# State-space layer with norms and an FP4-quantised gated feed-forward block

A Trainium2 kernel in raw Bass, and a series of changes to it. Each change is traced through the code, then its result is given.

The kernel processes 64 tiles of 128 positions. In a setup phase PE transposes x from xRaw and ACT copies it into xT, the weights are quantised in wX and wM by Pool, ACT and DVE, then transposed and split into high and low F32R parts, and chunk states are chained into statesHi and statesLo. The tile phase reuses the columns of scratch for its working views: `run` emits two peeled rounds and a loop, in which each engine works on several tiles at different lags. PE forms the layer output in yb, the gate and up products in gu and the down projection, while ACT, DVE and Pool do the norms, the block quantisation and the splits, and the sync queue issues the DMAs. Semaphores raised for each tile and compared with `done(h, m)` or `done_dma(h, m)` order these steps across the engines.

## The kernel

This version passes the check below. Parts that the changes do not touch are left out, as marked.

~~~python
from contextlib import ExitStack
import concourse.bass as bass
from concourse import mybir
F32 = mybir.dt.float32
F32R = mybir.dt.float32r
ALU = mybir.AluOpType
ACT = mybir.ActivationFunctionType
AX_X = mybir.AxisListType.X
P = 128
CHUNK = 8
SUPER = 8
BLOCK = 16
LN_EPS = 1e-5
MAGIC = float(2 ** 22)
LEAST = 1.25 * MAGIC
MIN_SCALE = 1e-12
SIXTH = 1.0 / 6.0
SIXTH_UP = (1.0 + 2.0 ** -22) / 6.0
def ssm_fp4_ffn(nc, x, A, B, C, D, gamma, beta, w_gate, w_up, w_down, out):
    BATCH, SEQ, H = x.shape
    N = A.shape[0]
    FF = w_gate.shape[0]
    KH = H // P
    HALVES = BATCH * SEQ // (P * CHUNK)
    TILES = HALVES * CHUNK
    CHUNKS = BATCH * SEQ // CHUNK
    CPB = SEQ // CHUNK
    SPB = CPB // SUPER
    SUPERS = BATCH * SPB
    ROUNDS = SPB.bit_length() - 1
    LOG_C = CHUNK.bit_length() - 1
    LOG_S = SUPER.bit_length() - 1
    SQUARES = LOG_C + LOG_S + ROUNDS
    PAIRS = CHUNKS // 512
    BPP = BATCH // PAIRS
    HB = H // BLOCK
    FB = FF // BLOCK
    FH = FF // 2
    GU = 2 * FF
    KD = [0, 128, 256, 384, 512, 576]
    TWICE = KD[-2] + P - KD[-1]
    KDA = 3
    NKD = len(KD)
    assert CHUNK * N == P and SUPER == CHUNK and SUPERS == P and BATCH == 4
    assert H == 2 * P and FF == 704 and PAIRS == 2 and 2 * GU // P == 22
    WG_ROWS = GU // P
    W_COLS = WG_ROWS * H + KH * FF
    W_PIECES = [(0, 3 * H), (3 * H, 3 * H), (6 * H, 3 * H), (9 * H, 2 * H),
                (WG_ROWS * H, FF), (WG_ROWS * H + FF, FF)]
    W_GROUPS = [(0, "gu", 0, 2), (1, "gu", 2, 2), (1, "gu", 4, 2), (2, "gu", 6, 2), (2, "gu", 8, 1),
                (3, "gu", 9, 2), (4, "dA", 0, 0), (4, "dB", 0, 0), (5, "dA", 1, 0), (5, "dB", 1, 0)]
    STATES_AFTER = {11: 0, 19: 1}
    POWERS_FROM = 2
    GROUPS_FROM = max(STATES_AFTER)
    CHAIN_FROM = GROUPS_FROM + 2
    LINKS = ROUNDS + 4
    ABS_AFTER = {9: (0,), 11: (1, 2), 15: (3,), 19: (4, 5)}
    PART_FROM = 4 * (HALVES - KH)
    FILL_STATES = {-1: range(0, 4), 0: range(4, CHUNK)}
    FILL_CHAIN = {1: tuple(range(LINKS))}
    RING = 4
    with ExitStack() as ctx:
        def sb(name, shape, dt=F32):
            return ctx.enter_context(nc.sbuf_tensor(name, shape, dt))
        def bank(name):
            return ctx.enter_context(nc.psum_tensor(name, [P, 512], F32))
        def sem(name):
            return ctx.enter_context(nc.semaphore(name))
        ident = sb("ident", [P, P])
        neg_half = sb("neg_half", [P, 1])
        eps = sb("eps", [P, 1])
        gamma_b = sb("gamma_b", [P, H])
        beta_b = sb("beta_b", [P, H])
        dHi = sb("dHi", [P, KH, H], F32R)
        dLo = sb("dLo", [P, KH, H], F32R)
        cStack = sb("cStack", [3 * N, H], F32R)
        wguHi = sb("wguHi", [P, KH, GU], F32R)
        wguLo = sb("wguLo", [P, KH, GU], F32R)
        wdHi = sb("wdHi", [P, NKD, H], F32R)
        wdLo = sb("wdLo", [P, NKD, H], F32R)
        xT = sb("xT", [P, CHUNK, KH, CHUNKS])
        statesHi = sb("statesHi", [P, CHUNKS], F32R)
        statesLo = sb("statesLo", [P, CHUNKS], F32R)
        dRaw = sb("dRaw", [P, KH, H])
        cRaw = sb("cRaw", [P, KH, N])
# ... lines 86 to 91 left out
        sRev = sb("sRev", [N, 2 * SUPER, N])
        fLast = sb("fLast", [N, CHUNKS])
        carry = sb("carry", [N, BATCH, SPB + 1])
        enter = sb("enter", [P, SUPERS])
        scratch = sb("scratch", [P, 2 * W_COLS + 2 * CHUNK * H])
        wX = scratch[:, 0:W_COLS]
        wM = scratch[:, W_COLS:2 * W_COLS]
        xRaw = scratch[:, 2 * W_COLS:].rearrange("p (b k) -> p b k", b=2)
        wAm = sb("wAm", [P, 3, W_COLS // BLOCK])
        used = [0]
        def view(width):
            at = used[0]
            used[0] += width
            assert used[0] <= 2 * W_COLS + 2 * CHUNK * H
            return scratch[:, at:at + width]
        hx = view(2 * FF).rearrange("p (b k) -> p b k", b=2)
        hq = view(2 * FF).rearrange("p (b k) -> p b k", b=2)
        silu = view(2 * FF).rearrange("p (b k) -> p b k", b=2)
        x1 = view(CHUNK * H).rearrange("p (b k) -> p b k", b=CHUNK)
        xq = view(2 * H).rearrange("p (b k) -> p b k", b=2)
        xm = view(2 * H).rearrange("p (b k) -> p b k", b=2)
        x1p = view(RING * H).rearrange("p (b k) -> p b k", b=RING)
        xb = view(RING * H).rearrange("p (b k) -> p b k", b=RING)
        junk = view(H)
        xtHi = sb("xtHi", [P, 2, KH, P], F32R)
        xtLo = sb("xtLo", [P, 2, KH, P], F32R)
        htHi = sb("htHi", [P, 2, NKD, P], F32R)
        htLo = sb("htLo", [P, 2, NKD, P], F32R)
        xtTile = sb("xtTile", [P, RING, KH, P])
        stTile = sb("stTile", [3 * N, RING, P], F32R)
        tHi = sb("tHi", [P, 2, KH, P], F32R)
        tLo = sb("tLo", [P, 2, KH, P], F32R)
        qPad = htHi[:, :, 0:SUPER // 2, :].bitcast(F32)
        cHi = xtHi[0:N, 0, :, :].rearrange("p c k -> p (c k)")
        cLo = xtLo[0:N, 0, :, :].rearrange("p c k -> p (c k)")
        xTile = view(RING * H).rearrange("p (b k) -> p b k", b=RING)
        outTile = view(RING * H).rearrange("p (b k) -> p b k", b=RING)
        nr2t = sb("nr2t", [P, CHUNK]); nr3t = sb("nr3t", [P, CHUNK])
        ms1 = sb("ms1", [P, CHUNK]); ve1t = sb("ve1t", [P, CHUNK]); rs1 = sb("rs1", [P, CHUNK])
# ... lines 131 to 136 left out
        gu = ctx.enter_context(nc.psum_tensor("gu", [P, 3 * 512], F32))
        yb = bank("yb")
        turned = ctx.enter_context(nc.psum_tensor("turned", [P, 2 * 512], F32))
        grid = ctx.enter_context(nc.psum_tensor("grid", [P, 2 * 512], F32))
        GU_CUTS = [(0, 512), (512, 1024), (1024, GU)]
# ... lines 142 to 148 left out
        xtBank = [yb, gu[:, 1024:1536]]
        dBank = turned[:, 512:1024]
        cBank = turned[:, 0:512]
        wbanks = [turned[:, 0:512], grid[:, 512:1024], grid[:, 0:512]]
        fBank = [gu[:, 512:1024], turned[:, 512:1024]]
        chainBank = [gu[:, 0:512], grid[:, 0:512]]
        s_small = sem("s_small"); s_bcast = sem("s_bcast")
        s_wload = [sem(f"s_wload{q}") for q in range(4)]
        s_xload = [sem("s_xload0"), sem("s_xload1")]
        s_const = sem("s_const"); s_qpad0 = sem("s_qpad0"); s_qpad = sem("s_qpad"); s_cstack = sem("s_cstack")
        s_dT = sem("s_dT"); s_dDone = sem("s_dDone")
        s_pw = sem("s_pw"); s_pwc = sem("s_pwc"); s_g = sem("s_g"); s_gc = sem("s_gc")
        s_xt = sem("s_xt"); s_xtc = sem("s_xtc")
        s_loc = sem("s_loc"); s_last = sem("s_last"); s_wzero = sem("s_wzero")
        s_link = [sem("s_link0"), sem("s_link1")]; s_linkc = [sem("s_linkc0"), sem("s_linkc1")]
        s_st_ps = sem("s_st_ps"); s_sthi = sem("s_sthi"); s_states = sem("s_states")
        s_wam = sem("s_wam"); s_wxn = sem("s_wxn"); s_wm = sem("s_wm"); s_wg = sem("s_wg")
        s_wq = sem("s_wq"); s_wt = sem("s_wt"); s_whi = sem("s_whi"); s_wlo = sem("s_wlo")
        s_ld = [sem(f"s_ld{r}") for r in range(RING)]
        s_ldt = [sem(f"s_ldt{r}") for r in range(RING)]
        s_ldx = [sem(f"s_ldx{r}") for r in range(RING)]
        s_st = [sem(f"s_st{r}") for r in range(RING)]
        s_thi = sem("s_thi"); s_tlo = sem("s_tlo")
# ... lines 172 to 188 left out
        out_v = out.rearrange("b (h p t) d -> (b h) p t d", p=P, t=CHUNK)
        def blocks(ap):
            return ap.rearrange("p (b k) -> p b k", k=BLOCK)
        def each_block(ap, n):
            return ap.unsqueeze(2).to_broadcast([P, n, BLOCK])
        PEELED = 2
        def run(eng, ops, after={}):
            last = max(lag for _, lag in ops)
            def step(h, i, inside):
                for op, lag in ops:
                    if inside or 0 <= CHUNK * h + i - lag < TILES:
                        op(h, i - lag)
            for h in range(PEELED):
                for i in range(CHUNK):
                    step(h, i, False)
                    for extra in after.get(CHUNK * h + i, ()):
                        extra()
            with eng.Fori(PEELED, HALVES) as h:
                for i in range(CHUNK):
                    step(h, i, True)
            for i in range(last):
                step(HALVES, i, False)
        def done(h, m):
            return h * CHUNK + (m + 1)
        def done_dma(h, m):
            return h * (16 * CHUNK // RING) + 16 * (m // RING + 1)
        def w_target(g, low):
            _, what, k, n = W_GROUPS[g]
            src = wbanks[g % 3]
            if what == "gu":
                dst = (wguLo if low else wguHi)[:, :, k * P:(k + n) * P].rearrange("p c (r k) -> p r c k", k=P)
                return dst, src[:, 0:n * KH * P].rearrange("p (r c k) -> p r c k", r=n, c=KH)
            first = 0 if what == "dA" else KDA
            return ((wdLo if low else wdHi)[:, first:first + KDA, k * P:(k + 1) * P],
                    src[:, 0:KDA * P].rearrange("p (c k) -> p c k", k=P))
        def as_f32(ap):
            return ap.bitcast(F32)
        SPP = SUPERS // PAIRS
        def last_chunks(p, c):
            cols = fLast[:, p * SPP * SUPER:(p + 1) * SPP * SUPER]
            return cols.rearrange("p (b s c) -> p b s c", b=BPP, c=SUPER)[:, :, :, c]
        def by_batch(ap):
            return ap.rearrange("p (b s) -> p b s", b=BPP)
        block = ctx.enter_context(nc.Block())
        @block.sync
        def _(sp):
            def load_x(h):
                if h >= 2:
                    sp.wait_ge(s_xt, 4 * (h - 1))
                sp.dma_start(xRaw[:, h % 2, :], x_v[h].rearrange("p t d -> p (t d)")).then_inc(s_xload[h % 2], 16)
# ... lines 239 to 249 left out
            def gate_rows(a, b):
                return w_gate[a * P:b * P, :].rearrange("(r p) k -> p r k", p=P)
            sp.dma_start(wg[:, 0:rows3, :], gate_rows(0, rows3)).then_inc(s_wload[0], 16)
            sp.dma_start(wg[:, rows3:full, :], gate_rows(rows3, full)).then_inc(s_wload[1], 16)
            sp.dma_start(wg[0:part, full, :], w_gate[full * P:FF, :]).then_inc(s_wload[1], 16)
            sp.dma_start(wg[part:P, full, :], w_up[0:P - part, :]).then_inc(s_wload[1], 16)
            load_x(2)
            sp.dma_start(wg[:, full + 1:WG_ROWS, :],
                         w_up[P - part:FF, :].rearrange("(r p) k -> p r k", p=P)).then_inc(s_wload[2], 16)
            load_x(3)
            sp.dma_start(wX[:, WG_ROWS * H:].rearrange("p (r k) -> p r k", k=FF),
                         w_down.rearrange("(r p) k -> p r k", p=P)).then_inc(s_wload[3], 16)
            load_x(4)
            sp.dma_start(gamma_b[:, :], gamma.unsqueeze(0).to_broadcast([P, H])).then_inc(s_bcast, 16)
            sp.dma_start(beta_b[:, :], beta.unsqueeze(0).to_broadcast([P, H])).then_inc(s_bcast, 16)
            sp.wait_ge(s_dDone, 2)
            for q, part_ in enumerate((cHi, cLo, cHi)):
                sp.dma_start(as_f32(cStack[N * q:N * q + N, :]), as_f32(part_)).then_inc(s_cstack, 16)
            load_x(5)
            sp.wait_ge(s_qpad0, 1)
            sp.wait_ge(s_gc, KH)
            for c in range(SUPER):
                r = SUPER - 1 - c
                sp.dma_start(qPad[N * r:N * r + N, c // 4, c % 4, :],
                             qRev[:, 0:CHUNK, :].rearrange("p a n -> p (a n)")).then_inc(s_qpad, 16)
            for h in range(6, HALVES):
                load_x(h)
            def load_columns(h, m):
                j, r = m % CHUNK, m % RING
                cols = bass.ds((h + m // CHUNK) * P, P)
                sp.dma_start(xtTile[:, r, :, :], xT[:, j, :, cols]).then_inc(s_ldt[r], 16)
            def load_states(h, m):
                j, r = m % CHUNK, m % RING
                cols = bass.ds((h + m // CHUNK) * P, P)
                rows = slice(N * (CHUNK - 1 - j), N * (CHUNK - j))
                for q, part_ in enumerate((statesHi, statesHi, statesLo)):
                    sp.dma_start(as_f32(stTile[N * q:N * q + N, r, :]), as_f32(part_[rows, cols])).then_inc(s_ld[r], 16)
            sp.wait_ge(s_xtc, 4)
            for tile in range(RING):
# ... lines 289 to 291 left out
            sp.wait_ge(s_xt, 4 * HALVES)
            sp.wait_ge(s_wlo, len(W_GROUPS))
            def load(h, m):
                j, r = m % CHUNK, m % RING
# ... lines 296 to 305 left out
            def store(h, m):
                j, r = m % CHUNK, m % RING
                sp.wait_ge(s_out, done(h, m))
                sp.dma_start(out_v[h + m // CHUNK, :, j, :], outTile[:, r, :]).then_inc(s_st[r], 16)
# ... lines 310 to 313 left out
        def _(pool):
            nc.gpsimd.memset(ident[:, :], 0.0).then_inc(s_const, 1)
            nc.gpsimd.memset(neg_half[:, :], -0.5)
            nc.gpsimd.memset(eps[:, :], LN_EPS)
            nc.gpsimd.memset(gPad[:, :, P:], 0.0)
            nc.gpsimd.memset(carry[:, :, 0:1], 0.0)
            nc.gpsimd.memset(sRev[:, SUPER + 1:, :], 0.0)
            pool.wait_ge(s_const, 1)
            nc.gpsimd.affine_select(out=ident[:, :], in_=ident[:, :], compare_op=ALU.not_equal, fill=1.0,
                                    base=0, pattern=[[-1, P]], channel_multiplier=1).then_inc(s_const, 1)
            nc.gpsimd.memset(qPad, 0.0).then_inc(s_qpad0, 1)
            def w_norm(k):
                at, n = W_PIECES[k]
                b0, nb = at // BLOCK, n // BLOCK
                pool.wait_ge(s_wam, k + 1)
                nc.gpsimd.tensor_tensor(blocks(wX[:, at:at + n]), blocks(wX[:, at:at + n]),
                                        each_block(wAm[:, 0, b0:b0 + nb], nb), ALU.mult).then_inc(s_wxn, 1)
            def w_scale(k):
                at, n = W_PIECES[k]
                b0, nb = at // BLOCK, n // BLOCK
                pool.wait_ge(s_wg, k + 1)
                nc.gpsimd.tensor_tensor(blocks(wM[:, at:at + n]), blocks(wM[:, at:at + n]),
                                        each_block(wAm[:, 1, b0:b0 + nb], nb), ALU.mult).then_inc(s_wq, 1)
            for k in range(len(W_PIECES) + 1):
                if k < len(W_PIECES):
                    w_norm(k)
                if k >= 1:
                    w_scale(k - 1)
            pool.wait_ge(s_bcast, 32)
            pool.wait_ge(s_wlo, len(W_GROUPS))
            nc.gpsimd.memset(as_f32(wdHi[0:TWICE, NKD - 1, :]), 0.0)
            nc.gpsimd.memset(as_f32(wdLo[0:TWICE, NKD - 1, :]), 0.0).then_inc(s_wzero, 1)
            def add_beta(h, m):
                r = m % RING
                pool.wait_ge(s_ldx[r], done_dma(h, m))
                nc.gpsimd.tensor_tensor(xb[:, r, :], xTile[:, r, :], beta_b[:, :], ALU.add).then_inc(s_xb, 1)
            def rstd(src, dst, ready, signal):
                def op(h, m):
                    j = m % CHUNK
                    pool.wait_ge(ready, done(h, m))
                    nc.gpsimd.tensor_tensor(dst[:, j:j + 1], src[:, j:j + 1], neg_half[:, :], ALU.pow).then_inc(signal, 1)
                return op
            def t_lo(h, m):
                pool.wait_ge(s_thi, done(h, m))
                nc.gpsimd.tensor_tensor(tLo[:, m % 2, :, :], xtTile[:, m % RING, :, :], as_f32(tHi[:, m % 2, :, :]),
                                        ALU.subtract).then_inc(s_tlo, 1)
            def x_norm(h, m):
                pool.wait_ge(s_amx, done(h, m))
                nc.gpsimd.tensor_tensor(blocks(xq[:, m % 2, :]), blocks(x1[:, m % CHUNK, :]),
                                        each_block(xRc[:, m % 4, :], HB), ALU.mult).then_inc(s_xnx, 1)
            def x_scale(h, m):
                pool.wait_ge(s_gx, done(h, m))
                nc.gpsimd.tensor_tensor(blocks(xm[:, m % 2, :]), blocks(xm[:, m % 2, :]),
                                        each_block(xSc[:, m % 4, :], HB), ALU.mult).then_inc(s_qx, 1)
            def h_norm(h, m):
                pool.wait_ge(s_amh, done(h, m))
                nc.gpsimd.tensor_tensor(blocks(hx[:, m % 2, :]), blocks(hx[:, m % 2, :]),
                                        each_block(hRc[:, m % 4, :], FB), ALU.mult).then_inc(s_xnh, 1)
            def h_scale(h, m):
                pool.wait_ge(s_gh, done(h, m))
                nc.gpsimd.tensor_tensor(blocks(hq[:, m % 2, :]), blocks(hq[:, m % 2, :]),
                                        each_block(hSc[:, m % 4, :], FB), ALU.mult).then_inc(s_qh, 1)
            pow1 = rstd(ve1t, rs1, s_ve1, s_pow1)
            pow2 = rstd(ve2t, rs2, s_ve2, s_pow2)
            pow3 = rstd(ve3t, rs3, s_ve3, s_pow3)
            run(pool, [(h_norm, 6), (x_scale, 4), (pow3, 10), (t_lo, 0), (add_beta, 0), (x_norm, 3), (pow2, 2),
                       (h_scale, 6), (pow1, 1)])
        @block.scalar
        def _(act):
            def power_copy(k, dst, cols):
                act.wait_ge(s_pw, k)
                nc.scalar.copy(dst, pwBank[0:N, cols[0]:cols[1]].rearrange("p (a n) -> p a n", n=N)).then_inc(s_pwc, 1)
# ... lines 386 to 397 left out
            def g_copy():
                for c in range(KH):
                    act.wait_ge(s_g, c + 1)
                    nc.scalar.copy(gPad[:, c, 0:P], gBank[c][:, 0:P]).then_inc(s_gc, 1)
            act.wait_ge(s_const, 2)
            def xt_copy(u):
                h, t = u // 4, 2 * (u % 4)
                act.wait_ge(s_xt, u + 1)
                src = xtBank[u % 2][:, :].rearrange("p (t c k) -> p t c k", t=2, c=KH)
                nc.scalar.copy(xT[:, t:t + 2, :, h * P:(h + 1) * P], src).then_inc(s_xtc, 1)
            def w_abs(k):
                at, n = W_PIECES[k]
                act.wait_ge(s_wxn, k + 1)
                nc.scalar.activation(wM[:, at:at + n], wX[:, at:at + n], ACT.Abs, scale=MAGIC).then_inc(s_wm, 1)
            def w_hi(g):
                act.wait_ge(s_wt, g + 1)
                dst, src = w_target(g, 0)
                nc.scalar.copy(dst, src).then_inc(s_whi, 1)
            def last_states(p):
                act.wait_ge(s_loc, BPP * (p + 1))
                nc.scalar.copy(fLast[:, p * 512:(p + 1) * 512], fBank[p][0:N, :]).then_inc(s_last, 1)
            def states_hi(p):
                act.wait_ge(s_st_ps, p + 1)
                nc.scalar.copy(statesHi[:, p * 512:(p + 1) * 512], fBank[p][:, :]).then_inc(s_sthi, 1)
            for u in range(4 * HALVES):
                xt_copy(u)
                if u == POWERS_FROM:
                    act.wait_ge(s_small, 64)
                    nc.scalar.copy(power[:, 0, :], aRaw[:, :]).then_inc(s_pwc, 1)
                    nc.scalar.copy(qRev[:, CHUNK, :], ident[0:N, 0:N]).then_inc(s_pwc, 1)
                    nc.scalar.copy(sRev[:, SUPER, :], ident[0:N, 0:N]).then_inc(s_pwc, 1)
                if 0 <= u - POWERS_FROM < SQUARES:
                    powers(u - POWERS_FROM)
# ... lines 431 to 438 left out
                if u - CHAIN_FROM == LINKS:
                    states_hi(0)
            act.wait_ge(s_wlo, len(W_GROUPS))
            def mean_square(h, m):
                j = m % CHUNK
                act.wait_ge(s_y, done(h, m))
                nc.scalar.activation(junk, yb[:, 0:H], ACT.Square, scale=1.0 / 16.0,
                                     accum_out=ms1[:, j:j + 1]).then_inc(s_sq1, 1)
            def plus_eps(src, dst, scale, ready, signal):
                def op(h, m):
                    j = m % CHUNK
                    act.wait_ge(ready, done(h, m))
                    nc.scalar.activation(dst[:, j:j + 1], src[:, j:j + 1], ACT.Identity, bias=eps[:, :],
                                         scale=scale).then_inc(signal, 1)
                return op
            def neg_mean(src, dst, ready, signal):
                def op(h, m):
                    j = m % CHUNK
                    act.wait_ge(ready, done(h, m))
                    nc.scalar.mul(dst[:, j:j + 1], src[:, j:j + 1], -1.0 / H).then_inc(signal, 1)
                return op
            def spread(buf, ring, mean, dst, ready, signal):
                def op(h, m):
                    j = m % CHUNK
                    act.wait_ge(ready, done(h, m))
                    nc.scalar.activation(junk, buf[:, m % ring, :], ACT.Square, bias=mean[:, j:j + 1],
                                         accum_out=dst[:, j:j + 1]).then_inc(signal, 1)
                return op
            def x_abs(h, m):
                act.wait_ge(s_xnx, done(h, m))
                nc.scalar.activation(xm[:, m % 2, :], xq[:, m % 2, :], ACT.Abs, scale=MAGIC).then_inc(s_mx, 1)
            def t_hi(h, m):
                r = m % RING
                act.wait_ge(s_ldt[r], done_dma(h, m))
                nc.scalar.copy(tHi[:, m % 2, :, :], xtTile[:, r, :, :]).then_inc(s_thi, 1)
            def x_hi(h, m):
                act.wait_ge(s_tx, done(h, m))
                nc.scalar.copy(xtHi[:, m % 2, :, :].rearrange("p c k -> p (c k)"), xt).then_inc(s_xhi, 1)
            def silu_gate(h, m):
                act.wait_ge(s_gate, done(h, m))
                nc.scalar.activation(silu[:, m % 2, :], gu[:, 0:FF], ACT.Silu).then_inc(s_silu, 1)
            def h_abs(h, m):
                tile = h * CHUNK + m
                act.wait_ge(s_xnh, done(h, m))
                if not isinstance(tile, int) or tile >= 1:
                    act.wait_ge(s_gh, done(h, m - 1))
                else:
                    act.wait_ge(s_linkc[1], LINKS - 1)
                nc.scalar.activation(hm, hx[:, m % 2, :], ACT.Abs, scale=MAGIC).then_inc(s_mh, 1)
            def h_hi(h, m):
                act.wait_ge(s_t, done(h, m))
                nc.scalar.copy(htHi[:, m % 2, :, :].rearrange("p c k -> p (c k)"), ht).then_inc(s_hi, 1)
            ve1 = plus_eps(ms1, ve1t, 1.0, s_sq1, s_ve1)
            ve2 = plus_eps(ss2, ve2t, 1.0 / H, s_sq2, s_ve2)
# ... lines 493 to 497 left out
            def mean_times_rstd(mean, rs, dst, ready, signal):
                def op(h, m):
                    j = m % CHUNK
                    act.wait_ge(ready, done(h, m))
                    nc.scalar.activation(dst[:, j:j + 1], mean[:, j:j + 1], ACT.Identity,
                                         scale=rs[:, j:j + 1]).then_inc(signal, 1)
                return op
            def norm2(h, m):
                j, r = m % CHUNK, m % RING
                act.wait_ge(s_nr2, done(h, m))
                nc.scalar.activation(x1[:, j, :], x1p[:, r, :], ACT.Identity, bias=nr2t[:, j:j + 1],
                                     scale=rs2[:, j:j + 1]).then_inc(s_x1, 1)
# ... lines 510 to 524 left out
        def _(dve):
            def own(ins):
                dve_own[0] += 1
                ins.then_inc(s_dve, 1)
                dve.wait_ge(s_dve, dve_own[0])
            dve.wait_ge(s_const, 2)
            dve.wait_ge(s_dT, 1)
            own(nc.vector.tensor_reduce(csum[:, 0:KH], dBank.rearrange("p (c k) -> p c k", c=KH), AX_X, ALU.add))
# ... lines 533 to 556 left out
            def w_round(k):
                at, n = W_PIECES[k]
                wx, wm = wX[:, at:at + n], wM[:, at:at + n]
                dve.wait_ge(s_wm, k + 1)
                own(nc.vector.scalar_tensor_tensor(out=wx, in0=wm, scalar=LEAST, in1=wx, op0=ALU.max, op1=ALU.add))
                nc.vector.scalar_tensor_tensor(out=wm, in0=wm, scalar=LEAST, in1=wx, op0=ALU.max,
                                               op1=ALU.subtract, reverse1=True).then_inc(s_wg, 1)
            def w_lo(g):
                dve.wait_ge(s_whi, g + 1)
                hi, _ = w_target(g, 0)
                dst, src = w_target(g, 1)
                nc.vector.tensor_tensor(dst, src, as_f32(hi), ALU.subtract).then_inc(s_wlo, 1)
            def link(p, k):
                bank_ = chainBank[p]
# ... lines 571 to 575 left out
                elif k == 1:
                    dve.wait_ge(s_last, p + 1)
                    ins = nc.vector.tensor_tensor(mine[:, :, 1:], by_batch(bank_[0:N, 0:SPP]),
                                                  last_chunks(p, SUPER - 1), ALU.add)
# ... lines 580 to 586 left out
            def states_lo(p):
                dve.wait_ge(s_sthi, p + 1)
                cols = slice(p * 512, (p + 1) * 512)
                nc.vector.tensor_tensor(statesLo[:, cols], fBank[p][:, :], as_f32(statesHi[:, cols]),
                                        ALU.subtract).then_inc(s_states, 1)
# ... lines 592 to 603 left out
            def scale_gamma(h, m):
                j = m % CHUNK
                dve.wait_ge(s_pow1, done(h, m))
                nc.vector.scalar_tensor_tensor(out=yb[:, 0:H], in0=yb[:, 0:H], scalar=rs1[:, j:j + 1],
                                               in1=gamma_b[:, :], op0=ALU.mult, op1=ALU.mult).then_inc(s_u, 1)
            def add_x(h, m):
                j, r = m % CHUNK, m % RING
                dve.wait_ge(s_xb, done(h, m))
                dve.wait_ge(s_u, done(h, m))
                nc.vector.scalar_tensor_tensor(out=x1p[:, r, :], in0=yb[:, 0:H], scalar=1.0, in1=xb[:, r, :],
                                               op0=ALU.mult, op1=ALU.add,
                                               accum_out=sum2[:, j:j + 1]).then_inc(s_x1p, 1)
            def x_max(h, m):
                dve.wait_ge(s_x1, done(h, m))
                nc.vector.tensor_reduce(xAm[:, m % 4, :], blocks(x1[:, m % CHUNK, :]), AX_X, ALU.max,
                                        apply_absolute_value=True).then_inc(s_xam, 1)
            def x_scale(h, m):
                dve.wait_ge(s_xam, done(h, m))
                nc.vector.tensor_scalar(xSc[:, m % 4, :], xAm[:, m % 4, :], SIXTH, MIN_SCALE, ALU.mult,
                                        ALU.max).then_inc(s_xsc, 1)
            def x_recip(h, m):
                dve.wait_ge(s_xsc, done(h, m))
                nc.vector.reciprocal(xRc[:, m % 4, :], xSc[:, m % 4, :]).then_inc(s_amx, 1)
            def x_sum(h, m):
                v, mg = xq[:, m % 2, :], xm[:, m % 2, :]
                dve.wait_ge(s_mx, done(h, m))
                nc.vector.scalar_tensor_tensor(out=v, in0=mg, scalar=LEAST, in1=v, op0=ALU.max,
                                               op1=ALU.add).then_inc(s_xsum, 1)
            def x_grid(h, m):
                v, mg = xq[:, m % 2, :], xm[:, m % 2, :]
                dve.wait_ge(s_xsum, done(h, m))
                nc.vector.scalar_tensor_tensor(out=mg, in0=mg, scalar=LEAST, in1=v, op0=ALU.max,
                                               op1=ALU.subtract, reverse1=True).then_inc(s_gx, 1)
            def x_lo(h, m):
                dve.wait_ge(s_xhi, done(h, m))
                nc.vector.tensor_tensor(xtLo[:, m % 2, :, :].rearrange("p c k -> p (c k)"), xt,
                                        as_f32(xtHi[:, m % 2, :, :]).rearrange("p c k -> p (c k)"),
                                        ALU.subtract).then_inc(s_xlo, 1)
            def times_up(h, m):
                dve.wait_ge(s_silu, done(h, m))
                dve.wait_ge(s_up, done(h, m))
                nc.vector.tensor_tensor(hx[:, m % 2, :], silu[:, m % 2, :], gu[:, FF:GU], ALU.mult).then_inc(s_h, 1)
            def h_max(h, m):
                dve.wait_ge(s_h, done(h, m))
                nc.vector.tensor_reduce(amH, blocks(hx[:, m % 2, :]), AX_X, ALU.max,
                                        apply_absolute_value=True).then_inc(s_ham, 1)
            def h_scale(h, m):
                dve.wait_ge(s_ham, done(h, m))
                nc.vector.tensor_scalar(hSc[:, m % 4, :], amH, SIXTH, MIN_SCALE, ALU.mult,
                                        ALU.max).then_inc(s_hsc, 1)
            def h_recip(h, m):
                dve.wait_ge(s_hsc, done(h, m))
                nc.vector.reciprocal(hRc[:, m % 4, :], hSc[:, m % 4, :]).then_inc(s_amh, 1)
            def h_sum(h, m):
                v = hx[:, m % 2, :]
                dve.wait_ge(s_mh, done(h, m))
                nc.vector.scalar_tensor_tensor(out=v, in0=hm, scalar=LEAST, in1=v, op0=ALU.max,
                                               op1=ALU.add).then_inc(s_hsum, 1)
            def h_grid(h, m):
                dve.wait_ge(s_hsum, done(h, m))
                nc.vector.scalar_tensor_tensor(out=hq[:, m % 2, :], in0=hm, scalar=LEAST, in1=hx[:, m % 2, :],
                                               op0=ALU.max, op1=ALU.subtract, reverse1=True).then_inc(s_gh, 1)
            def h_lo(h, m):
                dve.wait_ge(s_hi, done(h, m))
                nc.vector.tensor_tensor(htLo[:, m % 2, :, :].rearrange("p c k -> p (c k)"), ht,
                                        as_f32(htHi[:, m % 2, :, :]).rearrange("p c k -> p (c k)"),
                                        ALU.subtract).then_inc(s_lo, 1)
            def add_x1(h, m):
                j = m % CHUNK
                dve.wait_ge(s_dn, done(h, m))
                nc.vector.scalar_tensor_tensor(out=x1[:, j, :], in0=db, scalar=1.0, in1=x1[:, j, :],
                                               op0=ALU.mult, op1=ALU.add,
                                               accum_out=sum3[:, j:j + 1]).then_inc(s_r, 1)
# ... lines 677 to 682 left out
        def _(pe):
            pe.wait_ge(s_const, 2)
            def d_and_c():
                for c in range(KH):
# ... lines 687 to 693 left out
            def pw(e):
                return power[:, 2 * e, :]
            def pwT(e):
                return power[:, 2 * e + 1, :]
            copies = [3]
            def powers(e):
                pe.wait_ge(s_pwc, copies[0])
                if e == 0:
                    nc.tensor.transpose(pwBank[0:N, 0:N], aRaw[:, :], ident[0:N, 0:N]).then_inc(s_pw, 1)
                    copies[0] += 2
                    return
# ... lines 705 to 717 left out
            def g_products():
                pe.wait_ge(s_pwc, copies[0])
                for c in range(KH):
                    nc.tensor.matmul(gBank[c][:, 0:P], bRaw[:, c * P:(c + 1) * P],
                                     qRev[:, 1:CHUNK + 1, :].rearrange("p a n -> p (a n)"),
                                     start=True, stop=True).then_inc(s_g, 1)
            def x_transposes(u):
                h, t = u // 4, 2 * (u % 4)
# ... lines 726 to 734 left out
            def w_transposes(g):
                piece, what, k, n = W_GROUPS[g]
                pe.wait_ge(s_wq, piece + 1)
                if g >= 3:
                    pe.wait_ge(s_wlo, g - 2)
                to = wbanks[g % 3]
                if what == "gu":
                    for q in range(n * KH):
                        at = k * H + q * P
                        ins = nc.tensor.transpose(to[:, q * P:(q + 1) * P], wM[:, at:at + P], ident[:, :])
                else:
                    for q, row in enumerate(KD[:KDA] if what == "dA" else KD[KDA:]):
                        at = WG_ROWS * H + k * FF + row
                        ins = nc.tensor.transpose(to[:, q * P:(q + 1) * P], wM[:, at:at + P], ident[:, :])
                ins.then_inc(s_wt, 1)
            def chunk_states(b, positions=range(CHUNK)):
                pe.wait_ge(s_gc, KH)
                pe.wait_ge(s_xtc, 4 * KH * (b + 1))
                for t in positions:
                    for c in range(KH):
                        ins = nc.tensor.matmul(fBank[b // BPP][:, b % BPP * CPB:(b % BPP + 1) * CPB],
                                               gPad[:, c, N * t:N * t + P], xT[:, t, c, b * CPB:(b + 1) * CPB],
                                               start=(b % BPP == 0 and t == 0 and c == 0),
                                               stop=(t == CHUNK - 1 and c == KH - 1), skip_group_check=True)
                if CHUNK - 1 in positions:
                    ins.then_inc(s_loc, 1)
            def flat(ap):
                return ap.rearrange("p a n -> p (a n)")
            def link(p, k):
                to = chainBank[p]
                mine = carry[:, p * BPP:(p + 1) * BPP, :]
                if k == 0:
                    pe.wait_ge(s_last, p + 1)
                    pe.wait_ge(s_pwc, copies[0])
                    for c in range(SUPER - 1):
# ... lines 770 to 774 left out
                if k == 1:
                    nc.tensor.matmul(to[0:N, 0:SPP], pwT(LOG_C), enter[0:N, p * SPP:(p + 1) * SPP],
                                     start=True, stop=True).then_inc(s_link[p], 1)
                elif k < ROUNDS + 2:
                    nc.tensor.matmul(to[0:N, 0:SPP], pwT(LOG_C + LOG_S + k - 2), mine[:, :, 1:],
                                     start=True, stop=True).then_inc(s_link[p], 1)
                elif k == ROUNDS + 2:
                    nc.tensor.matmul(to[:, 0:SPP], flat(sRev[:, 1:1 + SUPER, :]), mine[:, :, 0:SPB],
                                     start=True, stop=True).then_inc(s_link[p], 1)
                else:
                    pe.wait_ge(s_qpad, 16 * SUPER)
                    cols = fBank[p][:, :].rearrange("p (s c) -> p s c", c=SUPER)
                    for c in range(SUPER):
# ... lines 788 to 804 left out
                    w_transposes(u - GROUPS_FROM)
                if 0 <= u - CHAIN_FROM < LINKS:
                    link(0, u - CHAIN_FROM)
                if 0 <= u - PART_FROM < CHUNK:
                    chunk_states(2, (u - PART_FROM,))
            pe.wait_ge(s_xtc, 4 * HALVES)
            pe.wait_ge(s_states, 1)
            pe.wait_ge(s_wlo, len(W_GROUPS))
            pe.wait_ge(s_cstack, 48)
            def split_products(to, terms, first=True):
                passes = [(l, r) for (lh, ll), (rh, rl) in terms for l, r in ((lh, rh), (lh, rl), (ll, rh))]
                for q, (l, r) in enumerate(passes):
                    ins = nc.tensor.matmul(to, l, r, start=(first and q == 0), stop=(q == len(passes) - 1))
                return ins
            def layer(h, m):
                r = m % RING
                tile = h * CHUNK + m
                pe.wait_ge(s_tlo, done(h, m))
                pe.wait_ge(s_ld[r], 3 * done_dma(h, m))
                if not isinstance(tile, int) or tile >= 1:
                    pe.wait_ge(s_x1p, done(h, m - 1))
                nc.tensor.matmul(yb[:, 0:H], stTile[:, r, :], cStack[:, :], start=True, stop=False)
                split_products(yb[:, 0:H], [((tHi[:, m % 2, c, :], tLo[:, m % 2, c, :]), (dHi[:, c, :], dLo[:, c, :]))
                                            for c in range(KH)], first=False).then_inc(s_y, 1)
            def x_turn(h, m):
                tile = h * CHUNK + m
# ... lines 831 to 836 left out
            def ffn_up(k):
                first, last = GU_CUTS[k]
                def op(h, m):
                    tile = h * CHUNK + m
                    if k == 0:
                        pe.wait_ge(s_xlo, done(h, m))
                    if not isinstance(tile, int) or tile >= 1:
                        pe.wait_ge([s_silu, s_h, s_hsc][k], done(h, m - 1))
                    ins = split_products(gu[:, first:last],
                                         [((xtHi[:, m % 2, c, :], xtLo[:, m % 2, c, :]),
                                           (wguHi[:, c, first:last], wguLo[:, c, first:last])) for c in range(KH)])
                    if k >= 1:
                        ins.then_inc([s_gate, s_up][k - 1], 1)
                return op
            def h_turn(h, m):
                tile = h * CHUNK + m
                pe.wait_ge(s_qh, done(h, m))
                if not isinstance(tile, int) or tile >= 1:
                    pe.wait_ge(s_lo, done(h, m - 1))
                    pe.wait_ge(s_r, done(h, m - 1))
                else:
                    pe.wait_ge(s_states, PAIRS)
                if isinstance(tile, int) and tile + 2 >= TILES:
                    pe.wait_ge(s_xlo, TILES)
                else:
                    pe.wait_ge(s_xlo, done(h, m + 2))
                for q, row in enumerate(KD):
                    ins = nc.tensor.transpose(ht[:, q * P:(q + 1) * P], hq[:, m % 2, row:row + P], ident[:, :])
                ins.then_inc(s_t, 1)
            def ffn_down(h, m):
                tile = h * CHUNK + m
                pe.wait_ge(s_lo, done(h, m))
                if isinstance(tile, int) and tile == 0:
                    pe.wait_ge(s_wzero, 1)
                split_products(db, [((htHi[:, m % 2, q, :], htLo[:, m % 2, q, :]), (wdHi[:, q, :], wdLo[:, q, :]))
                                    for q in range(NKD)]).then_inc(s_dn, 1)
            chunk_states(BATCH - 1, FILL_STATES[-1])
            gu0, gu1, gu2 = (ffn_up(k) for k in range(3))
            run(pe, [(h_turn, 6), (gu1, 4), (gu2, 4), (x_turn, 3), (layer, 0), (ffn_down, 6), (gu0, 3)],
                {step_: [*(lambda ts=ts: chunk_states(BATCH - 1, ts) for ts in (FILL_STATES.get(step_),) if ts),
                         *(lambda k=k: link(1, k) for k in FILL_CHAIN.get(step_, ()))] for step_ in range(CHUNK)})
_INS = ['L0_attn_x', 'L0_attn_A', 'L0_attn_B', 'L0_attn_C', 'L0_attn_D', 'L0_attn_gamma', 'L0_attn_beta',
        'L0_ffn_w_gate', 'L0_ffn_w_up', 'L0_ffn_w_down']
_OUTS = [((4, 2048, 256), 'float32')]
def kernel(**inputs):
# ... lines 882 to 887 left out
    for name in _INS:
        a = _np.ascontiguousarray(inputs[name])
        arrays[f"in_{name}_dram"] = a
        args.append(nc.dram_tensor(f"in_{name}_dram", a.shape, _mybir.dt.from_np(a.dtype), kind="ExternalInput").ap())
    for i, (shape, dtype) in enumerate(_OUTS):
        dt = _mybir.dt.from_np(_np.dtype(dtype))
        args.append(nc.dram_tensor(f"out_{i}_dram", shape, dt, kind="ExternalOutput").ap())
# ... lines 895 to 899 left out
~~~

## The check

Each version is built for the chip and then run in the instruction-level simulator with its race detector on. The run must end, and the outputs must be finite and agree with the reference within bounds. A version can fail by a data race (a PSUM bank conflict among them), a semaphore race, a deadlock, NaN or inf, wrong values, a read of memory that it has not written, or a refusal by the build. The simulator fills memory that was never written with NaN and refuses most reads of bytes that still belong to an earlier tile.

## Change 1, to the kernel above

~~~diff
--- before.py
+++ after.py
@@ -73,7 +73,7 @@
         beta_b = sb("beta_b", [P, H])
         dHi = sb("dHi", [P, KH, H], F32R)
         dLo = sb("dLo", [P, KH, H], F32R)
-        cStack = sb("cStack", [3 * N, H], F32R)
+        cStack = sb("cStack", [P, H], F32R)
         wguHi = sb("wguHi", [P, KH, GU], F32R)
         wguLo = sb("wguLo", [P, KH, GU], F32R)
         wdHi = sb("wdHi", [P, NKD, H], F32R)
@@ -118,7 +118,7 @@
         htHi = sb("htHi", [P, 2, NKD, P], F32R)
         htLo = sb("htLo", [P, 2, NKD, P], F32R)
         xtTile = sb("xtTile", [P, RING, KH, P])
-        stTile = sb("stTile", [3 * N, RING, P], F32R)
+        stTile = sb("stTile", [P, RING, P], F32R)
         tHi = sb("tHi", [P, 2, KH, P], F32R)
         tLo = sb("tLo", [P, 2, KH, P], F32R)
         qPad = htHi[:, :, 0:SUPER // 2, :].bitcast(F32)
@@ -155,7 +155,7 @@
         s_small = sem("s_small"); s_bcast = sem("s_bcast")
         s_wload = [sem(f"s_wload{q}") for q in range(4)]
         s_xload = [sem("s_xload0"), sem("s_xload1")]
-        s_const = sem("s_const"); s_qpad0 = sem("s_qpad0"); s_qpad = sem("s_qpad"); s_cstack = sem("s_cstack")
+        s_const = sem("s_const"); s_qpad0 = sem("s_qpad0"); s_qpad = sem("s_qpad"); s_cstack = sem("s_cstack"); s_pad = sem("s_pad")
         s_dT = sem("s_dT"); s_dDone = sem("s_dDone")
         s_pw = sem("s_pw"); s_pwc = sem("s_pwc"); s_g = sem("s_g"); s_gc = sem("s_gc")
         s_xt = sem("s_xt"); s_xtc = sem("s_xtc")
@@ -263,6 +263,7 @@
             sp.dma_start(gamma_b[:, :], gamma.unsqueeze(0).to_broadcast([P, H])).then_inc(s_bcast, 16)
             sp.dma_start(beta_b[:, :], beta.unsqueeze(0).to_broadcast([P, H])).then_inc(s_bcast, 16)
             sp.wait_ge(s_dDone, 2)
+            sp.wait_ge(s_pad, 1)
             for q, part_ in enumerate((cHi, cLo, cHi)):
                 sp.dma_start(as_f32(cStack[N * q:N * q + N, :]), as_f32(part_)).then_inc(s_cstack, 16)
             load_x(5)
@@ -322,6 +323,8 @@
             nc.gpsimd.affine_select(out=ident[:, :], in_=ident[:, :], compare_op=ALU.not_equal, fill=1.0,
                                     base=0, pattern=[[-1, P]], channel_multiplier=1).then_inc(s_const, 1)
             nc.gpsimd.memset(qPad, 0.0).then_inc(s_qpad0, 1)
+            nc.gpsimd.memset(as_f32(cStack[:, :]), 0.0)
+            nc.gpsimd.memset(as_f32(stTile[:, :, :]), 0.0).then_inc(s_pad, 1)
             def w_norm(k):
                 at, n = W_PIECES[k]
                 b0, nb = at // BLOCK, n // BLOCK
~~~

The change widens cStack and stTile from 3 * N to P partitions, zeroes both on the Pool queue, and makes the sync queue wait on a new semaphore, s_pad, before filling cStack. Two things are to be checked: whether s_pad, raised by the stTile memset alone, also orders the cStack memset before the cStack DMAs, and whether every load_states DMA and layer's full-height matmul follow the stTile memset.

The Pool program puts `nc.gpsimd.memset(as_f32(cStack[:, :]), 0.0)` directly ahead of the stTile memset, and the second carries `.then_inc(s_pad, 1)`. Both cover 128 partitions, so each of the eight Q7 cores has a share of both. The Trainium skill's page "GPSIMD Engine Reference" says that a core starts the next instruction once its share of the last is finished, and that an instruction completes when all eight cores are done. s_pad at 1 therefore covers both memsets, and `sp.wait_ge(s_pad, 1)` stands above the three cStack DMAs. Pool needs only its own s_const to get there, so the wait ends.

load_states is defined below that wait on the same sync queue, so its DMAs follow the zeroing; they rewrite rows 0 to 47. layer waits for `s_ld[r]` at `3 * done_dma(h, m)`, which is 48 for tile 0, and PE has passed `pe.wait_ge(s_cstack, 48)`. Rows 48 to 127 hold zero in both operands and add nothing to yb.

Verdict: it passes the check.

Result: the version passed the check.

## Change 2, to the kernel above

~~~diff
--- before.py
+++ after.py
@@ -73,7 +73,7 @@
         beta_b = sb("beta_b", [P, H])
         dHi = sb("dHi", [P, KH, H], F32R)
         dLo = sb("dLo", [P, KH, H], F32R)
-        cStack = sb("cStack", [3 * N, H], F32R)
+        cStack = sb("cStack", [P, H], F32R)
         wguHi = sb("wguHi", [P, KH, GU], F32R)
         wguLo = sb("wguLo", [P, KH, GU], F32R)
         wdHi = sb("wdHi", [P, NKD, H], F32R)
@@ -118,7 +118,7 @@
         htHi = sb("htHi", [P, 2, NKD, P], F32R)
         htLo = sb("htLo", [P, 2, NKD, P], F32R)
         xtTile = sb("xtTile", [P, RING, KH, P])
-        stTile = sb("stTile", [3 * N, RING, P], F32R)
+        stTile = sb("stTile", [P, RING, P], F32R)
         tHi = sb("tHi", [P, 2, KH, P], F32R)
         tLo = sb("tLo", [P, 2, KH, P], F32R)
         qPad = htHi[:, :, 0:SUPER // 2, :].bitcast(F32)
~~~

The change declares cStack and stTile with P partitions in place of 3 * N and alters nothing else. Two things are to be checked: whether every row of stTile[:, r, :] and cStack[:, :] that layer's first matmul reads has been written by then, and whether the cStack DMAs and load_states still place their three N-row pieces on matching rows of the two buffers.

N is 16, so `3 * N` was 48 rows and P is 128. layer's first matmul takes `stTile[:, r, :]` and `cStack[:, :]` whole, so its contraction now runs over 128 rows. load_states fills stTile with three DMAs into `stTile[N * q:N * q + N, r, :]`, q from 0 to 2, which are rows 0 to 47. The gate in front of the matmul, `3 * done_dma(h, m)`, is 48 for tile 0: three DMAs of 16 and nothing more. Rows 48 to 127 of the slot are read without having been written.

The pieces themselves still match: statesHi, statesHi, statesLo stand on the same row ranges as cHi, cLo, cHi, and a taller buffer moves none of them. cStack has the same fault in rows 48 to 127, but stTile is the stationary operand, which must be in the array before cStack streams past it, so stTile is met first. On a chip, leftover bytes of these rows would be multiplied into yb.

Verdict: it reads memory that it has not written, or goes out of bounds.

Result: the version read memory that it had not written, or went out of bounds.

~~~text
RuntimeError: Attempt to read data for sbuf tensor stTile (id: 40) accessed memory that's partially uninitialized
~~~

## Change 3, to the kernel above

~~~diff
--- before.py
+++ after.py
@@ -106,6 +106,7 @@
             return scratch[:, at:at + width]
         hx = view(2 * FF).rearrange("p (b k) -> p b k", b=2)
         hq = view(2 * FF).rearrange("p (b k) -> p b k", b=2)
+        hTail = view(2 * P).rearrange("p (b k) -> p b k", b=2)
         silu = view(2 * FF).rearrange("p (b k) -> p b k", b=2)
         x1 = view(CHUNK * H).rearrange("p (b k) -> p b k", b=CHUNK)
         xq = view(2 * H).rearrange("p (b k) -> p b k", b=2)
@@ -811,10 +812,10 @@
             pe.wait_ge(s_states, 1)
             pe.wait_ge(s_wlo, len(W_GROUPS))
             pe.wait_ge(s_cstack, 48)
-            def split_products(to, terms, first=True):
+            def split_products(to, terms, first=True, last=True):
                 passes = [(l, r) for (lh, ll), (rh, rl) in terms for l, r in ((lh, rh), (lh, rl), (ll, rh))]
                 for q, (l, r) in enumerate(passes):
-                    ins = nc.tensor.matmul(to, l, r, start=(first and q == 0), stop=(q == len(passes) - 1))
+                    ins = nc.tensor.matmul(to, l, r, start=(first and q == 0), stop=(last and q == len(passes) - 1))
                 return ins
             def layer(h, m):
                 r = m % RING
~~~

The change reserves an unused view, hTail, in scratch between hq and silu, which shifts all later views, and gives split_products a last parameter that defaults to True. Two things are to be checked: whether each shifted view is first written only after the last reads of the wX, wM or xRaw columns it now covers, and whether all views still fit within scratch.

hTail takes columns 2816 to 3071, so silu ends at 4479, x1 at 6527, xq at 7039, xm at 7551, x1p at 8575, xb at 9599, junk at 9855 and xTile at 10879. wX ends at 4223 and wM at 8447, with xRaw behind; silu now reaches into wM and x1p into xRaw. w_transposes reads wM last, after w_scale, which waits on s_wg until w_round has ended each piece's work in wX, and its s_wt passes through w_hi and w_lo to s_wlo, 10 in all. xt_copy raises s_xtc to 32 only after s_xt has counted all 32 groups of transposes out of xRaw. PE waits for both totals before layer, and junk, x1p, x1, xq, xm, silu and outTile are all written downstream of layer's s_y. load, which fills xTile for xb, stands below sync's waits on s_xt 32 and s_wlo.

outTile ends after 11904 columns of scratch's 12544, and hAm, hSc and hRc take 528 more, which makes 12432, so `assert used[0] <= 2 * W_COLS + 2 * CHUNK * H` holds. With `last` at True, `stop` is what it was.

Verdict: it passes the check.

Result: the version passed the check.

## Change 4, on top of change 3

~~~diff
--- before.py
+++ after.py
@@ -37,8 +37,8 @@
     FB = FF // BLOCK
     FH = FF // 2
     GU = 2 * FF
-    KD = [0, 128, 256, 384, 512, 576]
-    TWICE = KD[-2] + P - KD[-1]
+    KD = [0, 128, 256, 384, 512, 640]
+    REST = FF - KD[-1]
     KDA = 3
     NKD = len(KD)
     assert CHUNK * N == P and SUPER == CHUNK and SUPERS == P and BATCH == 4
@@ -98,6 +98,7 @@
         wM = scratch[:, W_COLS:2 * W_COLS]
         xRaw = scratch[:, 2 * W_COLS:].rearrange("p (b k) -> p b k", b=2)
         wAm = sb("wAm", [P, 3, W_COLS // BLOCK])
+        wTwice = sb("wTwice", [P, KH, P])
         used = [0]
         def view(width):
             at = used[0]
@@ -160,7 +161,7 @@
         s_dT = sem("s_dT"); s_dDone = sem("s_dDone")
         s_pw = sem("s_pw"); s_pwc = sem("s_pwc"); s_g = sem("s_g"); s_gc = sem("s_gc")
         s_xt = sem("s_xt"); s_xtc = sem("s_xtc")
-        s_loc = sem("s_loc"); s_last = sem("s_last"); s_wzero = sem("s_wzero")
+        s_loc = sem("s_loc"); s_last = sem("s_last"); s_wzero = sem("s_wzero"); s_wtwice = sem("s_wtwice")
         s_link = [sem("s_link0"), sem("s_link1")]; s_linkc = [sem("s_linkc0"), sem("s_linkc1")]
         s_st_ps = sem("s_st_ps"); s_sthi = sem("s_sthi"); s_states = sem("s_states")
         s_wam = sem("s_wam"); s_wxn = sem("s_wxn"); s_wm = sem("s_wm"); s_wg = sem("s_wg")
@@ -224,6 +225,10 @@
                     src[:, 0:KDA * P].rearrange("p (c k) -> p c k", k=P))
         def as_f32(ap):
             return ap.bitcast(F32)
+        def k_chunk(ap, row):
+            if row + P <= FF:
+                return ap[:, row:row + P]
+            return ap[:, row:FF].unsqueeze(1).to_broadcast([P, P // REST, REST])
         SPP = SUPERS // PAIRS
         def last_chunks(p, c):
             cols = fLast[:, p * SPP * SUPER:(p + 1) * SPP * SUPER]
@@ -335,6 +340,12 @@
                 pool.wait_ge(s_wg, k + 1)
                 nc.gpsimd.tensor_tensor(blocks(wM[:, at:at + n]), blocks(wM[:, at:at + n]),
                                         each_block(wAm[:, 1, b0:b0 + nb], nb), ALU.mult).then_inc(s_wq, 1)
+                if at >= WG_ROWS * H:
+                    half = (at - WG_ROWS * H) // FF
+                    pool.wait_ge(s_wq, k + 1)
+                    nc.gpsimd.tensor_copy(wTwice[:, half, :].rearrange("p (b k) -> p b k", b=2),
+                                          wM[:, at + n - REST:at + n].unsqueeze(1).to_broadcast([P, 2, REST])
+                                          ).then_inc(s_wtwice, 1)
             for k in range(len(W_PIECES) + 1):
                 if k < len(W_PIECES):
                     w_norm(k)
@@ -342,8 +353,11 @@
                     w_scale(k - 1)
             pool.wait_ge(s_bcast, 32)
             pool.wait_ge(s_wlo, len(W_GROUPS))
-            nc.gpsimd.memset(as_f32(wdHi[0:TWICE, NKD - 1, :]), 0.0)
-            nc.gpsimd.memset(as_f32(wdLo[0:TWICE, NKD - 1, :]), 0.0).then_inc(s_wzero, 1)
+            nc.gpsimd.tensor_copy(wdHi[REST:P, NKD - 1, :], as_f32(wdLo[REST:P, NKD - 1, :])).then_inc(s_wzero, 1)
+            nc.gpsimd.tensor_copy(wdLo[0:REST, NKD - 1, :], as_f32(wdHi[0:REST, NKD - 1, :])).then_inc(s_wzero, 1)
+            pool.wait_ge(s_wzero, 2)
+            nc.gpsimd.memset(as_f32(wdLo[REST:P, NKD - 1, :]), 0.0).then_inc(s_wzero, 1)
+            pool.wait_ge(s_wzero, 3)
             def add_beta(h, m):
                 r = m % RING
                 pool.wait_ge(s_ldx[r], done_dma(h, m))
@@ -372,8 +386,13 @@
                                         each_block(hRc[:, m % 4, :], FB), ALU.mult).then_inc(s_xnh, 1)
             def h_scale(h, m):
                 pool.wait_ge(s_gh, done(h, m))
-                nc.gpsimd.tensor_tensor(blocks(hq[:, m % 2, :]), blocks(hq[:, m % 2, :]),
-                                        each_block(hSc[:, m % 4, :], FB), ALU.mult).then_inc(s_qh, 1)
+                nc.gpsimd.tensor_tensor(blocks(hq[:, m % 2, 0:KD[-1]]), blocks(hq[:, m % 2, 0:KD[-1]]),
+                                        each_block(hSc[:, m % 4, 0:KD[-1] // BLOCK], KD[-1] // BLOCK), ALU.mult)
+                nb = REST // BLOCK
+                nc.gpsimd.tensor_tensor(hTail[:, m % 2, :].rearrange("p (a b k) -> p a b k", a=2, k=BLOCK),
+                                        blocks(hq[:, m % 2, KD[-1]:FF]).unsqueeze(1).to_broadcast([P, 2, nb, BLOCK]),
+                                        each_block(hSc[:, m % 4, FB - nb:], nb).unsqueeze(1).to_broadcast([P, 2, nb, BLOCK]),
+                                        ALU.mult).then_inc(s_qh, 1)
             pow1 = rstd(ve1t, rs1, s_ve1, s_pow1)
             pow2 = rstd(ve2t, rs2, s_ve2, s_pow2)
             pow3 = rstd(ve3t, rs3, s_ve3, s_pow3)
@@ -746,7 +765,11 @@
                 else:
                     for q, row in enumerate(KD[:KDA] if what == "dA" else KD[KDA:]):
                         at = WG_ROWS * H + k * FF + row
-                        ins = nc.tensor.transpose(to[:, q * P:(q + 1) * P], wM[:, at:at + P], ident[:, :])
+                        if row + P <= FF:
+                            ins = nc.tensor.transpose(to[:, q * P:(q + 1) * P], wM[:, at:at + P], ident[:, :])
+                            continue
+                        pe.wait_ge(s_wtwice, k + 1)
+                        ins = nc.tensor.transpose(to[:, q * P:(q + 1) * P], wTwice[:, k, :], ident[:, :])
                 ins.then_inc(s_wt, 1)
             def chunk_states(b, positions=range(CHUNK)):
                 pe.wait_ge(s_gc, KH)
@@ -862,15 +885,19 @@
                 else:
                     pe.wait_ge(s_xlo, done(h, m + 2))
                 for q, row in enumerate(KD):
-                    ins = nc.tensor.transpose(ht[:, q * P:(q + 1) * P], hq[:, m % 2, row:row + P], ident[:, :])
+                    rows = hq[:, m % 2, row:row + P] if q < NKD - 1 else hTail[:, m % 2, :]
+                    ins = nc.tensor.transpose(ht[:, q * P:(q + 1) * P], rows, ident[:, :])
                 ins.then_inc(s_t, 1)
             def ffn_down(h, m):
                 tile = h * CHUNK + m
                 pe.wait_ge(s_lo, done(h, m))
                 if isinstance(tile, int) and tile == 0:
-                    pe.wait_ge(s_wzero, 1)
+                    pe.wait_ge(s_wzero, 3)
                 split_products(db, [((htHi[:, m % 2, q, :], htLo[:, m % 2, q, :]), (wdHi[:, q, :], wdLo[:, q, :]))
-                                    for q in range(NKD)]).then_inc(s_dn, 1)
+                                    for q in range(NKD - 1)], last=False)
+                nc.tensor.matmul(db, htHi[:, m % 2, NKD - 1, :], wdHi[:, NKD - 1, :], start=False, stop=False)
+                nc.tensor.matmul(db, htLo[:, m % 2, NKD - 1, :], wdLo[:, NKD - 1, :], start=False,
+                                 stop=True).then_inc(s_dn, 1)
             chunk_states(BATCH - 1, FILL_STATES[-1])
             gu0, gu1, gu2 = (ffn_up(k) for k in range(3))
             run(pe, [(h_turn, 6), (gu1, 4), (gu2, 4), (x_turn, 3), (layer, 0), (ffn_down, 6), (gu0, 3)],
~~~

The change makes the last FFN contraction chunk 64 rows, duplicated through hTail and wTwice, and folds its three split products into two matmuls over repacked wdHi and wdLo rows. Two things are to be checked: whether the s_wzero sequence leaves wdHi and wdLo with halves that make the two matmuls sum the three products, and whether hTail is rewritten only after h_turn has read it.

wTwice and hTail hold the last 64 columns twice, so after transposing and splitting, chunk 5 has equal halves: (hi, hi) in htHi and wdHi, (lo, lo) in htLo and wdLo. Pool waits for s_wlo, then copies wdLo rows 64 to 127 into wdHi, giving (hi, lo), and wdHi rows 0 to 63 into wdLo. These use different rows. Past `pool.wait_ge(s_wzero, 2)` the memset leaves wdLo as (hi, 0). The two matmuls then give hi·hi + hi·lo and lo·hi, and ffn_down waits for all three increments.

hTail has two slots, so tile m + 2 rewrites what h_turn read for tile m. h_scale waits on s_gh of m + 2, which rests through h_grid, h_abs, h_norm and times_up on s_up of m + 2. PE's list starts `(h_turn, 6), (gu1, 4), (gu2, 4)`: gu2 of m + 2 follows h_turn of m. The Trainium skill's page "TensorE: Matmul & The Clock Gate" says matmuls complete in program order, so that read has finished.

Verdict: it passes the check.

Result: the version passed the check.

## Change 5, on top of change 4

~~~diff
--- before.py
+++ after.py
@@ -73,7 +73,7 @@
         beta_b = sb("beta_b", [P, H])
         dHi = sb("dHi", [P, KH, H], F32R)
         dLo = sb("dLo", [P, KH, H], F32R)
-        cStack = sb("cStack", [3 * N, H], F32R)
+        cStack = sb("cStack", [P, H], F32R)
         wguHi = sb("wguHi", [P, KH, GU], F32R)
         wguLo = sb("wguLo", [P, KH, GU], F32R)
         wdHi = sb("wdHi", [P, NKD, H], F32R)
@@ -120,7 +120,7 @@
         htHi = sb("htHi", [P, 2, NKD, P], F32R)
         htLo = sb("htLo", [P, 2, NKD, P], F32R)
         xtTile = sb("xtTile", [P, RING, KH, P])
-        stTile = sb("stTile", [3 * N, RING, P], F32R)
+        stTile = sb("stTile", [P, RING, P], F32R)
         tHi = sb("tHi", [P, 2, KH, P], F32R)
         tLo = sb("tLo", [P, 2, KH, P], F32R)
         qPad = htHi[:, :, 0:SUPER // 2, :].bitcast(F32)
@@ -157,7 +157,7 @@
         s_small = sem("s_small"); s_bcast = sem("s_bcast")
         s_wload = [sem(f"s_wload{q}") for q in range(4)]
         s_xload = [sem("s_xload0"), sem("s_xload1")]
-        s_const = sem("s_const"); s_qpad0 = sem("s_qpad0"); s_qpad = sem("s_qpad"); s_cstack = sem("s_cstack")
+        s_const = sem("s_const"); s_qpad0 = sem("s_qpad0"); s_qpad = sem("s_qpad"); s_cstack = sem("s_cstack"); s_pad = sem("s_pad")
         s_dT = sem("s_dT"); s_dDone = sem("s_dDone")
         s_pw = sem("s_pw"); s_pwc = sem("s_pwc"); s_g = sem("s_g"); s_gc = sem("s_gc")
         s_xt = sem("s_xt"); s_xtc = sem("s_xtc")
@@ -225,10 +225,6 @@
                     src[:, 0:KDA * P].rearrange("p (c k) -> p c k", k=P))
         def as_f32(ap):
             return ap.bitcast(F32)
-        def k_chunk(ap, row):
-            if row + P <= FF:
-                return ap[:, row:row + P]
-            return ap[:, row:FF].unsqueeze(1).to_broadcast([P, P // REST, REST])
         SPP = SUPERS // PAIRS
         def last_chunks(p, c):
             cols = fLast[:, p * SPP * SUPER:(p + 1) * SPP * SUPER]
@@ -269,6 +265,7 @@
             sp.dma_start(gamma_b[:, :], gamma.unsqueeze(0).to_broadcast([P, H])).then_inc(s_bcast, 16)
             sp.dma_start(beta_b[:, :], beta.unsqueeze(0).to_broadcast([P, H])).then_inc(s_bcast, 16)
             sp.wait_ge(s_dDone, 2)
+            sp.wait_ge(s_pad, 1)
             for q, part_ in enumerate((cHi, cLo, cHi)):
                 sp.dma_start(as_f32(cStack[N * q:N * q + N, :]), as_f32(part_)).then_inc(s_cstack, 16)
             load_x(5)
@@ -328,6 +325,8 @@
             nc.gpsimd.affine_select(out=ident[:, :], in_=ident[:, :], compare_op=ALU.not_equal, fill=1.0,
                                     base=0, pattern=[[-1, P]], channel_multiplier=1).then_inc(s_const, 1)
             nc.gpsimd.memset(qPad, 0.0).then_inc(s_qpad0, 1)
+            nc.gpsimd.memset(as_f32(cStack[:, :]), 0.0)
+            nc.gpsimd.memset(as_f32(stTile[:, :, :]), 0.0).then_inc(s_pad, 1)
             def w_norm(k):
                 at, n = W_PIECES[k]
                 b0, nb = at // BLOCK, n // BLOCK
@@ -681,7 +680,7 @@
                                                op1=ALU.add).then_inc(s_hsum, 1)
             def h_grid(h, m):
                 dve.wait_ge(s_hsum, done(h, m))
-                nc.vector.scalar_tensor_tensor(out=hq[:, m % 2, :], in0=hm, scalar=LEAST, in1=hx[:, m % 2, :],
+                nc.vector.scalar_tensor_tensor(out=hq[:, m % 2, 0:FF], in0=hm, scalar=LEAST, in1=hx[:, m % 2, :],
                                                op0=ALU.max, op1=ALU.subtract, reverse1=True).then_inc(s_gh, 1)
             def h_lo(h, m):
                 dve.wait_ge(s_hi, done(h, m))
~~~

The change widens cStack and stTile to P partitions with Pool memsets signalled by s_pad, removes k_chunk, and writes h_grid's output slice as 0:FF. Two things are to be checked: whether the sync queue's s_pad wait orders both memsets before all DMAs into cStack and stTile, and whether the 0:FF slice covers exactly the hq columns that h_scale reads.

Pool queues the cStack memset, then the stTile memset with `.then_inc(s_pad, 1)`. Each spans 128 partitions, and every Q7 core finishes its 16 partitions of the first before it starts on the second. The increment comes when all eight cores have finished the second, so it vouches for both. On the sync queue `sp.wait_ge(s_pad, 1)` precedes the cStack loop, and load_states, defined further down, issues its stTile DMAs after it. These fill rows 0 to 47; PE waits for 48 on s_cstack and layer for `3 * done_dma(h, m)` on `s_ld[r]`, so its remaining 80 rows are zero in both operands. Nothing Pool does before the increment waits on the sync queue, so no circle forms.

`hq = view(2 * FF).rearrange("p (b k) -> p b k", b=2)` gives each buffer FF = 704 columns, so `0:FF` is the whole row that `:` named. h_scale reads 0 to 639 in its first instruction and 640 to 703 in its second, exactly those 704, after s_gh.

Verdict: it passes the check.

Result: the version passed the check.

## Change 6, on top of change 4

~~~diff
--- before.py
+++ after.py
@@ -73,7 +73,7 @@
         beta_b = sb("beta_b", [P, H])
         dHi = sb("dHi", [P, KH, H], F32R)
         dLo = sb("dLo", [P, KH, H], F32R)
-        cStack = sb("cStack", [3 * N, H], F32R)
+        cStack = sb("cStack", [P, H], F32R)
         wguHi = sb("wguHi", [P, KH, GU], F32R)
         wguLo = sb("wguLo", [P, KH, GU], F32R)
         wdHi = sb("wdHi", [P, NKD, H], F32R)
@@ -120,7 +120,7 @@
         htHi = sb("htHi", [P, 2, NKD, P], F32R)
         htLo = sb("htLo", [P, 2, NKD, P], F32R)
         xtTile = sb("xtTile", [P, RING, KH, P])
-        stTile = sb("stTile", [3 * N, RING, P], F32R)
+        stTile = sb("stTile", [P, RING, P], F32R)
         tHi = sb("tHi", [P, 2, KH, P], F32R)
         tLo = sb("tLo", [P, 2, KH, P], F32R)
         qPad = htHi[:, :, 0:SUPER // 2, :].bitcast(F32)
@@ -157,7 +157,7 @@
         s_small = sem("s_small"); s_bcast = sem("s_bcast")
         s_wload = [sem(f"s_wload{q}") for q in range(4)]
         s_xload = [sem("s_xload0"), sem("s_xload1")]
-        s_const = sem("s_const"); s_qpad0 = sem("s_qpad0"); s_qpad = sem("s_qpad"); s_cstack = sem("s_cstack")
+        s_const = sem("s_const"); s_qpad0 = sem("s_qpad0"); s_qpad = sem("s_qpad"); s_cstack = sem("s_cstack"); s_pad = sem("s_pad")
         s_dT = sem("s_dT"); s_dDone = sem("s_dDone")
         s_pw = sem("s_pw"); s_pwc = sem("s_pwc"); s_g = sem("s_g"); s_gc = sem("s_gc")
         s_xt = sem("s_xt"); s_xtc = sem("s_xtc")
@@ -225,10 +225,6 @@
                     src[:, 0:KDA * P].rearrange("p (c k) -> p c k", k=P))
         def as_f32(ap):
             return ap.bitcast(F32)
-        def k_chunk(ap, row):
-            if row + P <= FF:
-                return ap[:, row:row + P]
-            return ap[:, row:FF].unsqueeze(1).to_broadcast([P, P // REST, REST])
         SPP = SUPERS // PAIRS
         def last_chunks(p, c):
             cols = fLast[:, p * SPP * SUPER:(p + 1) * SPP * SUPER]
@@ -269,6 +265,7 @@
             sp.dma_start(gamma_b[:, :], gamma.unsqueeze(0).to_broadcast([P, H])).then_inc(s_bcast, 16)
             sp.dma_start(beta_b[:, :], beta.unsqueeze(0).to_broadcast([P, H])).then_inc(s_bcast, 16)
             sp.wait_ge(s_dDone, 2)
+            sp.wait_ge(s_pad, 1)
             for q, part_ in enumerate((cHi, cLo, cHi)):
                 sp.dma_start(as_f32(cStack[N * q:N * q + N, :]), as_f32(part_)).then_inc(s_cstack, 16)
             load_x(5)
@@ -328,6 +325,8 @@
             nc.gpsimd.affine_select(out=ident[:, :], in_=ident[:, :], compare_op=ALU.not_equal, fill=1.0,
                                     base=0, pattern=[[-1, P]], channel_multiplier=1).then_inc(s_const, 1)
             nc.gpsimd.memset(qPad, 0.0).then_inc(s_qpad0, 1)
+            nc.gpsimd.memset(as_f32(cStack[:, :]), 0.0)
+            nc.gpsimd.memset(as_f32(stTile[:, :, :]), 0.0).then_inc(s_pad, 1)
             def w_norm(k):
                 at, n = W_PIECES[k]
                 b0, nb = at // BLOCK, n // BLOCK
~~~

The change widens cStack and stTile to P partitions, zeroes them on the Pool queue, adds a new s_pad wait on the sync queue, and deletes the helper k_chunk. Two things are to be checked: whether s_pad reaching 1 means the unsignalled cStack memset has also finished before the cStack DMAs start, and whether rows 3 * N to P of both buffers are zero whenever layer reads them.

The cStack memset carries no increment; the stTile memset behind it raises s_pad. Core k owns partitions 16k to 16k + 15 of both, since both span 128 partitions. By the Trainium skill's page "GPSIMD Engine Reference" a core moves on when its own share is done, and the semaphore waits for all eight cores. For s_pad to reach 1, every core has ended its stTile share, and before that its cStack share. `sp.wait_ge(s_pad, 1)` then holds back the three DMAs into cStack, and Pool reaches the increment without waiting on the sync queue.

The cStack DMAs write `cStack[N * q:N * q + N, :]` for q of 0 to 2, rows 0 to 47, and load_states writes the same rows of stTile from below the wait. Rows 48 to 127 keep the memset's 0.0. PE passes `pe.wait_ge(s_cstack, 48)`, and layer waits for three DMAs per slot on `s_ld[r]`. Both counts come from DMAs issued after s_pad, so layer sees the zeros and adds 0 for those 80 rows.

Verdict: it passes the check.

Result: the version passed the check.

## Change 7, on top of change 1

~~~diff
--- before.py
+++ after.py
@@ -263,7 +263,6 @@
             sp.dma_start(gamma_b[:, :], gamma.unsqueeze(0).to_broadcast([P, H])).then_inc(s_bcast, 16)
             sp.dma_start(beta_b[:, :], beta.unsqueeze(0).to_broadcast([P, H])).then_inc(s_bcast, 16)
             sp.wait_ge(s_dDone, 2)
-            sp.wait_ge(s_pad, 1)
             for q, part_ in enumerate((cHi, cLo, cHi)):
                 sp.dma_start(as_f32(cStack[N * q:N * q + N, :]), as_f32(part_)).then_inc(s_cstack, 16)
             load_x(5)
~~~

The change removes the sync queue's wait on s_pad ahead of the cStack DMAs and leaves the Pool memsets of cStack and stTile in place. Two things are to be checked: whether the remaining waits order the cStack memset before the three DMAs that fill cStack, and whether they order the stTile memset before the first load_states DMAs.

Pool raises s_const to 2 with affine_select, then queues three memsets: qPad with `s_qpad0`, cStack with no increment, stTile with s_pad. Ahead of the three cStack DMAs the sync queue has load_x's waits, up to 12 on s_xt, and `sp.wait_ge(s_dDone, 2)`. cHi and cLo come out of PE's d_and_c, behind `pe.wait_ge(s_const, 2)`, and the first twelve groups of x transposes precede every `pe.wait_ge(s_wq, piece + 1)`, as weight groups begin at GROUPS_FROM, 19. ABS_AFTER puts ACT's first w_abs, which waits on Pool's s_wxn, behind xt_copy(9), and with two banks in xtBank the twelfth group needs no later copy. What sync learns of Pool ends at affine_select. `sp.wait_ge(s_qpad0, 1)` stands below these DMAs, and s_pad has lost its one waiter. The memset and the DMAs into rows 0 to 47 are unordered writes.

load_states copies statesHi and statesLo, which depend on `link(0, u - CHAIN_FROM)`, from u = 21, behind w_transposes that wait on Pool's w_scale, queued after both memsets; that place holds. The cStack DMAs do race with the zeroing, and nothing stops it from erasing C rows that have landed.

Verdict: it fails with a data race.

Result: the version failed with a data race.

~~~text
RaceCondition: Single-core race (core 0)
WRITE(cStack) without proper synchronization with prior op WRITE(cStack) which is Pool instruction #14, but this WRITE is only synchronized with Pool instructions through #12. The current op is SDMA packets on HWDGE queue of SP (qSPDynamicHW) engines 0,1,2,3,4,5,6,7,8,9,10,11,12,13,14,15 (#17 on engine 0).
Prior Instruction I-539 :  PL Memset out=[dt.float32@cStack_set:[[256, 128], [1, 256]]] mode=Const constant=0 
Current Instruction I-73 :  SP DMACopy wait:S[s_dDone]>=2 out=[dt.float32@cStack_set:[[256, 16], [1, 256]]] in=[dt.float32@xtHi_set:[[512, 16], [1, 256]]] queue=qSPDynamicHW mode=Copy oob_is_err=True cce_op=AluOpType.bypass single_packet=False ant_dge_precooked=False  update:S[s_cstack]+=16
~~~
